# A change to a kernel

A Trainium2 kernel in raw Bass. Each change is traced through the code before it is run; then its result is given, and at the end why.

## The inputs

From the reference program:

~~~python
kernel_name = 'mk_decoder_preln_d1_seqx_r4_9e4102'
~~~

The reference program's inputs, by name, type and shape:

~~~text
x: float32 [4, 512, 512]
ctx_2048: float32 [4, 512, 512]
L0_attn_W_qkv: float32 [8192, 512]
L0_attn_W_z: float32 [4096, 512]
L0_attn_W_b: float32 [32, 512]
L0_attn_W_a: float32 [32, 512]
L0_attn_conv_w: float32 [8192, 1, 4]
L0_attn_dt_bias: float32 [32]
L0_attn_A_log: float32 [32]
L0_attn_norm_w: float32 [128]
L0_attn_W_out: float32 [512, 4096]
L0_ffn_w1: float32 [2048, 512]
L0_ffn_w2: float32 [512, 2048]
~~~

## The kernel

This version passes the check below. Parts that the changes do not touch are left out, as marked.

~~~python
import concourse.bass as bass
from concourse import mybir
from contextlib import ExitStack
import numpy as np
P = 128
B, T, HID = 4, 512, 512
HC = HID // P
NT = B * T // P
NC = T // P
NKH, NVH = 16, 32
G = 8
HG = NVH // G
KG = NKH // G
QKV = 2 * KG + HG
TAPS = 4
# ... lines 16 to 26 left out
C_ID, C_LE, C_GT, C_ONE, C_STRICT, C_SIGN1, C_LEVEL = range(7)
CONST_COLS = 6 * P + 64 * len(LEVELS)
def wait_apart(eng, reached, first, semaphore, value):
    value = eng.to_reg(value) if not isinstance(value, int) else value
    eng.wait_ge(reached, first)
    eng.wait_ge(semaphore, value)
def constants():
# ... lines 34 to 36 left out
    for s in LEVELS:
        j = np.arange(64)[None, :]
        even = (j // s) * 2 * s + j % s
        tables.append((p == even) * 1.0 - (p // s == even // s + 1) * 1.0)
    return np.concatenate([np.asarray(a, np.float32) for a in tables], axis=1)
def build(nc, x, ctx, wqkv, wz, wab, convw, dtb, alog, normw, wout, w1, w2, consts, out, upto=3):
    xT_dram = nc.dram_tensor("xT_scratch", [B, P, HC * T], F32).ap()
    with ExitStack() as whole:
# ... lines 45 to 53 left out
        else:
            with nc.semaphore("dbg") as s_out, nc.Block() as block:
                @block.sync
                def _(sp):
                    sp.dma_start(out.rearrange("b (c p) h -> p (b c) h", p=P), xacc[:, :, :]).then_inc(s_out, 16)
                    sp.wait_ge(s_out, 16)
def prepare(nc, x, wab, dtb, alog, consts, xT_dram, xacc, con, scal):
    with ExitStack() as ctx:
        def sb(name, shape, dt=F32):
            return ctx.enter_context(nc.sbuf_tensor(name, shape, dt))
        def sem(name):
            return ctx.enter_context(nc.semaphore(name))
# ... lines 66 to 79 left out
        s_u, s_abs, s_exp, s_ln, s_na, s_sp, s_ea, s_b1, s_gate, s_cum, s_ec = (
            sem("a_" + n) for n in ("u", "abs", "exp", "ln", "na", "sp", "ea", "b1", "gate", "cum", "ec"))
        block = ctx.enter_context(nc.Block())
        @block.sync
        def _(sp):
# ... lines 85 to 98 left out
        def _(dve):
# ... lines 100 to 115 left out
            dve.tensor_tensor(u[:, :, :], raw[:, :, NVH:2 * NVH],
                              dtb_sb[:, :].unsqueeze(1).to_broadcast([P, NT, NVH]), ALU.add).then_inc(s_u, 1)
# ... lines 118 to 123 left out
            dve.tensor_tensor(scal[:, GLOG, :, :], soft[:, :, :],
                              nega[:, :].unsqueeze(1).to_broadcast([P, NT, NVH]), ALU.mult).then_inc(s_gate, 1)
# ... lines 126 to 130 left out
        def _(pool):
# ... lines 132 to 140 left out
        def _(pe):
# ... lines 142 to 144 left out
            with pe.Fori(0, B) as b:
# ... lines 146 to 155 left out
                for j in range(NC):
                    pe.wait_ge(s_xts, b * NC + (j + 1))
                    for k in range(HC):
                        last = pe.matmul(ps_ab[:, j * 64:(j + 1) * 64], xts[:, k, j * P:(j + 1) * P],
                                         wab_sb[:, k, :], start=(k == 0), stop=(k == HC - 1))
                last.then_inc(s_ab, 1)
            pe.wait_ge(s_gate, 2)
            for i, m in enumerate((C_LE, C_ONE, C_GT)):
# ... lines 164 to 166 left out
        def _(act):
            act.wait_ge(s_w, 48)
            act.activation(nega[:, :], alog_sb[:, :], ACT.Exp).then_inc(s_ea, 1)
            with act.Fori(0, B) as b:
                act.wait_ge(s_store, b * 16)
                act.wait_ge(s_ab, b)
                for j in range(NC):
                    act.wait_ge(s_tr, b * NC + (j + 1))
                    act.activation(xts[:, :, j * P:(j + 1) * P],
                                   ps_t[j % 2][:, :].rearrange("p (k n) -> p k n", k=HC), ACT.Copy).then_inc(s_xts, 1)
                act.wait_ge(s_ab, b + 1)
                act.activation(raw[:, bass.ds(b * NC, NC), :],
                               ps_ab[:, 0:NC * 64].rearrange("p (j n) -> p j n", j=NC), ACT.Copy).then_inc(s_raw, 1)
            act.wait_ge(s_raw, B)
            act.activation(eb[:, :, :], raw[:, :, 0:NVH], ACT.Exp, scale=-1.0).then_inc(s_exp, 1)
# ... lines 182 to 184 left out
            act.activation(soft[:, :, :], absu[:, :, :], ACT.Exp, scale=-1.0).then_inc(s_exp, 1)
            act.wait_ge(s_exp, 2)
            act.activation(absu[:, :, :], soft[:, :, :], ACT.Ln, bias=1.0).then_inc(s_ln, 1)
            for i, kind in enumerate((EG, EGC, EGCG)):
                act.wait_ge(s_cum, i + 1)
# ... lines 190 to 202 stand in the diff
    with ExitStack() as ctx:
        def sb(name, shape, dt=F32):
            return ctx.enter_context(nc.sbuf_tensor(name, shape, dt))
        sems = {}
        def sem(name):
            if name not in sems:
                sems[name] = ctx.enter_context(nc.semaphore("b_" + name))
            return sems[name]
        wqkv_sb = sb("wqkv_sb", [P, HC, QKV * P])
        wz_sb = sb("wz_sb", [P, HC, HG * P])
        wout_sb = sb("wout_sb", [P, HG, HID])
        cw = sb("cw", [P, QKV, TAPS])
        nw = sb("nw", [P, 1])
        xt = sb("xt", [P, HC, T])
# ... lines 217 to 219 left out
        cv = sb("cv", [P, 4, T])
        th = sb("th", [P, 2, T])
        kqT = sb("kqT", [P, 2, KG, T])
        vT = sb("vT", [P, HG, T])
        ktm = sb("ktm", [P, KG, NC, P])
        V = sb("V", [P, NC, HG, P])
        ss = sb("ss", [P, 2, NC, KG])
        ssm = sb("ssm", [P, 2, NC, KG])
        kn, knh = sb("kn", [P, NC, KG]), sb("knh", [P, NC, KG])
        kr2, rq = sb("kr2", [P, NC, KG]), sb("rq", [P, NC, KG])
        br2, br2e = sb("br2", [P, NC, HG]), sb("br2e", [P, NC, HG])
        gle = sb("gle", [P, 2, HG, P])
        D = sb("D", [P, NC, HG, P])
# ... lines 233 to 239 stand in the diff
        dP, dS = sb("dP", [P, HG, P]), sb("dS", [P, HG, P])
        S = sb("S", [P, HG, P])
        qs = sb("qs", [P, HG, P])
        y = sb("y", [P, 2, HG, P])
        yn = sb("yn", [P, HG, P])
        yT = sb("yT", [P, 2, HG, P])
        junk = sb("junk", [P, 4, P], BF16)
# ... lines 247 to 260 stand in the diff
        def over_heads(ap):
# ... lines 262 to 277 stand in the diff
        def at(eng, name, it, per, n):
            eng.wait_ge(sem(name), it * per + n)
# ... lines 280 to 285 stand in the diff
        @block.sync
        def _(sp):
            sp.dma_start(nw[:, :], normw).then_inc(sem("norm_in"), 16)
            with sp.Fori(0, G) as g:
                wait_apart(sp, sem("norm_in"), 16, sem("free_v"), g * (B * freed("v", NU - 1)) + freed("v", UNIT["z", NC - 1]))
                sp.dma_start(wqkv_sb[:, :, :].rearrange("p a n -> p (a n)"),
# ... lines 292 to 294 left out
                sp.dma_start(cw[:, :, :].rearrange("p a n -> p (a n)"),
                             convw[bass.ds(g, 1)].rearrange("a p n -> (a p) n")).then_inc(sem("w_in"), 16)
                sp.dma_start(xt[:, :, :].rearrange("p a n -> p (a n)"), xT_dram[0]).then_inc(sem("x_in"), 16)
                wait_apart(sp, sem("norm_in"), 16, sem("free_v"), g * (B * freed("v", NU - 1)) + freed("v", UNIT["out", NC - 1]))
                sp.dma_start(wout_sb[:, :, :].rearrange("p a n -> p (a n)"),
                             wout[bass.ds(g, 1)].rearrange("a p n -> (a p) n")).then_inc(sem("wo_in"), 16)
                with sp.Fori(1, B) as b:
                    was_read_before(sp, "v", g * B + b, "z", NC - 1)
                    sp.dma_start(xt[:, :, :].rearrange("p a n -> p (a n)"),
                                 xT_dram[bass.ds(b, 1)].rearrange("a p n -> (a p) n")).then_inc(sem("x_in"), 16)
# ... lines 305 to 326 stand in the diff
            def output(g, it, c):
                fill(pe, it, "out", c)
                pe.wait_ge(sem("wo_in"), (g + 1) * 16)
                was_read(pe, "a", it, "yT", c)
                for h in range(HG):
                    last = pe.matmul(slot("out", c)[:, :], yT[:, c % 2, h, :], wout_sb[:, h, :],
                                     start=(h == 0), stop=(h == HG - 1))
                last.then_inc(unit_full, 1)
            def y_to_channels(it, c):
                fill(pe, it, "yT", c)
                at(pe, "yn", it, NC, c + 1)
                for h in range(HG):
                    last = pe.transpose(slot("yT", c)[:, h * P:(h + 1) * P], yn[:, h, :], ident)
                last.then_inc(unit_full, 1)
            with pe.Fori(0, G) as g:
# ... lines 342 to 373 stand in the diff
                                at(pe, "first", it, NC, c + 1)
# ... lines 375 to 389 stand in the diff
                        wait_apart(pe, sem("w_in"), 48, sem("Tnew"), it * nl + nl - NC + c + 1)
                        for h in range(HG):
                            for o in (0, 64):
                                last = pe.matmul(lev(c)[o + 32:o + 64, h, 0:32], NTm[o:o + 32, c, h, o + 32:o + 64],
                                                 Tm[o:o + 32, c, h, o:o + 32], start=True, stop=True)
                        last.then_inc(sem("Y32_full"), 1)
                    for c in range(NC):
                        wait_apart(pe, sem("w_in"), 48, sem("Xnew"), it * nl + nl - NC + c + 1)
                        at(pe, "Y32", it, NC, c + 1)
                        for h in range(HG):
                            for o in (0, 64):
                                pe.matmul(lev(c)[o + 32:o + 64, h, 0:32], Xm[o + 32:o + 64, c, h, o + 32:o + 64],
                                          Yc[o + 32:o + 64, c, h, 0:32], start=True, stop=True)
                                last = pe.matmul(lev(c)[o:o + 32, h, 32:64], Yc[o + 32:o + 64, c, h, 0:32],
                                                 Xm[o + 32:o + 64, c, h, o + 32:o + 64], start=True, stop=True)
                        last.then_inc(sem("T32_full"), 1)
# ... lines 406 to 418 stand in the diff
                        tok = slice(c * P, (c + 1) * P)
                        if c > 0:
                            for i, (p, full) in enumerate(((pKS, "KS_full"), (pQS, "QS_full"))):
                                for n in range(KG):
# ... lines 423 to 425 left out
                                    last = pe.matmul(p[:, n * 256:(n + 1) * 256], kqT[:, i, n, tok],
# ... lines 427 to 429 left out
                        else:
                            was_read(pe, "v", it, "tv", HG - 1)
                        at(pe, "X64", it, NC, c + 1)
                        for h in range(HG):
                            if c > 0:
                                at(pe, "R", it, HG * (NC - 1), HG * (c - 1) + h + 1)
# ... lines 436 to 443 stand in the diff
                                at(pe, "X64", it, NC, 2)
                            for n in range(KG):
                                last = pe.matmul(pSU[:, n * 256:(n + 1) * 256], ktm[:, n, c, :],
                                                 dS[:, 2 * n:2 * n + 2, :].rearrange("p h n -> p (h n)"),
                                                 start=True, stop=True)
                            last.then_inc(sem("SU_full"), 1)
# ... lines 450 to 460 stand in the diff
        @block.scalar
        def _(act):
# ... lines 463 to 470 stand in the diff
                filled(act, it, "yT", c)
                act.activation(yT[:, c % 2, :, :].rearrange("p h n -> p (h n)"), slot("yT", c)[:, :], ACT.Copy,
                               scale=nw[:, 0:1]).then_inc(sem("free_a"), 1)
            act.activation(junk[:, 0, 0:1], con[:, 0:1], ACT.Copy).then_inc(sem("free_a"), freed("a", NU - 1))
            act.wait_ge(sem("norm_in"), 16)
            with act.Fori(0, G) as g:
# ... lines 477 to 525 stand in the diff
                        for o in (0, 64):
                            act.activation(Tm[o + 32:o + 64, c, :, o:o + 32], lev(c)[o + 32:o + 64, :, 0:32], ACT.Copy)
                            last = act.activation(Xm[o:o + 32, c, :, o + 32:o + 64], lev(c)[o:o + 32, :, 32:64], ACT.Copy)
# ... lines 529 to 543 stand in the diff
                            last.then_inc(sem("qs"), 1)
                        if c > 0:
# ... lines 546 to 549 left out
                        for h in range(HG):
                            last = act.activation(dP[:, h, :], pF[:, h * P:(h + 1) * P], ACT.Copy,
                                                  scale=br2[:, c, h:h + 1])
                        last.then_inc(sem("dP"), 1)
                        if c > 0:
                            y_by_channel(it, c - 1)
                    square_y(it, NC - 1)
# ... lines 557 to 562 stand in the diff
            def conv(it, n):
                was_read(dve, "a", it, "proj", n)
                for j in range(1, TAPS):
                    if j > 1:
                        at(dve, "taps", it, QKV * (TAPS - 2), n * (TAPS - 2) + j - 1)
                    o = cv[:, n % 4, j:T]
                    ins = dve.scalar_tensor_tensor(o, slot("proj", n)[:, 0:T - j], cw[:, n, TAPS - 1 - j:TAPS - j], o,
# ... lines 570 to 572 left out
                ins.then_inc(sem("free_v"), 1)
            def silu(it, n):
                at(dve, "tanh", it, QKV, n + 1)
                o = kqT[:, 0, n, :] if n < KG else kqT[:, 1, n - KG, :] if n < 2 * KG else vT[:, n - 2 * KG, :]
                dve.scalar_tensor_tensor(o, th[:, n % 2, :], 1.0, cv[:, n % 4, :], ALU.add, ALU.mult)\
                   .then_inc(sem("silu"), 1)
            def gate(it, c):
# ... lines 580 to 585 stand in the diff
                filled(dve, it, "out", c)
                row = xacc[:, bass.ds(b * NC + c, 1), :].rearrange("p a h -> p (a h)")
                was_read_before(dve, "v", it, "out", c)
                dve.tensor_tensor(row, slot("out", c)[:, :], row, ALU.add).then_inc(sem("free_v"), 1)
            dve.wait_ge(sem("w_in"), 48)
            with dve.Fori(0, G) as g:
# ... lines 592 to 626 stand in the diff
                                      Xm[:, c, :, :].rearrange("p h n -> p (h n)")).then_inc(sem("first"), 1)
                    for li, s in enumerate(LEVELS):
# ... lines 629 to 635 stand in the diff
                                          Tm[:, c, :, :].rearrange("p h n -> p (h n)")).then_inc(sem("Xnew"), 1)
                    for c in range(NC):
                        if c > 0:
                            at(dve, "KS_full", it, NC - 1, c)
                            for h in range(HG):
                                dve.scalar_tensor_tensor(R[:, h, :], pKS[:, h * P:(h + 1) * P], neg_eg[:, c, h:h + 1],
                                                         V[:, c, h, :], ALU.mult, ALU.add).then_inc(sem("R"), 1)
# ... lines 643 to 648 left out
                            dve.tensor_copy(S[:, :, :].rearrange("p h n -> p (h n)"), pSU[:, :]).then_inc(sem("S"), HG)
                        elif c < NC - 1:
# ... lines 651 to 654 left out
                                   .then_inc(sem("S"), 1)
                        yc = y[:, c % 2, :, :].rearrange("p h n -> p (h n)")
# ... lines 657 to 668 stand in the diff
        @block.gpsimd
        def _(pool):
            def per_head(ap):
                return ap.unsqueeze(2).to_broadcast([P, HG, P])
            le, strict, one, sign1 = (over_heads(cst(i)) for i in (C_LE, C_STRICT, C_ID, C_SIGN1))
            pool.wait_ge(sem("exponents"), 2)
            pool.wait_ge(sem("free_v"), 1)
# ... lines 676 to 682 stand in the diff
                    wait_apart(pool, sem("exponents"), 1, sem("cur"), it * KINDS + KINDS)
                    pool.tensor_scalar(neg_eg[:, :, :], cur[:, EG, :, :], -1.0, None, ALU.mult).then_inc(sem("neg"), 1)
                    for c in range(NC):
                        if c >= 2:
                            filled(pool, it, "D", c - 2)
                        pool.tensor_tensor(gle[:, c % 2, :, :], le, per_head(cur[:, GLOG, c, :]), ALU.mult)\
                            .then_inc(sem("gle"), 1)
                    for c in range(NC):
                        was_read(pool, "a", it, "D", c)
                        pool.tensor_tensor(D[:, c, :, :], D[:, c, :, :], le, ALU.mult).then_inc(sem("D"), 1)
                    for c in range(NC):
                        at(pool, "D", it, NC, c + 1)
                        pool.tensor_tensor(NTm[:, c, :, :], D[:, c, :, :], strict, ALU.mult).then_inc(sem("NTs"), 1)
                    wait_apart(pool, sem("exponents"), 1, sem("square"), it * SQUARES + 2 * KG * NC)
                    pool.tensor_scalar(ssm[:, :, :, :], ss[:, :, :, :], 4e-24, None, ALU.max).then_inc(sem("ssm"), 1)
                    at(pool, "ssm", it, 1, 1)
                    def power(out, i, e):
                        return pool.tensor_tensor(out[:, :, :], ssm[:, i, :, :],
                                                  e[:, 0:1].unsqueeze(2).to_broadcast([P, NC, KG]), ALU.pow)
# ... lines 702 to 705 left out
                    pool.tensor_tensor(br2[:, :, :].rearrange("p c (g e) -> p c g e", g=KG),
                                       cur[:, BETA, :, :].rearrange("p c (g e) -> p c g e", g=KG),
                                       kr2[:, :, :].unsqueeze(3).to_broadcast([P, NC, KG, 2]), ALU.mult)\
                        .then_inc(sem("br2"), 1)
                    wait_apart(pool, sem("exponents"), 1, sem("powers"), it * 3 + 2)
                    pool.tensor_scalar(knh[:, :, :], kn[:, :, :], 0.5, None, ALU.mult).then_inc(sem("kscale"), 1)
# ... lines 712 to 714 left out
                    for c in range(NC):
                        at(pool, "NTs", it, NC, c + 1)
                        pool.tensor_tensor(NTm[:, c, :, :], NTm[:, c, :, :], per_head(br2[:, c, :]), ALU.mult)\
                            .then_inc(sem("NTb"), 1)
                    for c in range(NC):
                        at(pool, "NT_raw", it, NC, c + 1)
                        pool.tensor_tensor(NTm[:, c, :, :], NTm[:, c, :, :], one, ALU.add).then_inc(sem("NT"), 1)
                        at(pool, "NT", it, NC, c + 1)
                        pool.tensor_tensor(Xm[:, c, :, :], NTm[:, c, :, :], sign1, ALU.mult).then_inc(sem("X2"), 1)
                    at(pool, "powers", it, 3, 3)
                    for c in range(NC):
                        was_read(pool, "v", it, "z", c)
                        z4 = zs[:, c, :].rearrange("p (g n) -> p g n", g=KG)
                        pool.tensor_tensor(z4, z4, rq[:, c, :].unsqueeze(2).to_broadcast([P, KG, 2 * P]), ALU.mult)\
                            .then_inc(sem("zs"), 1)
                    for c in range(NC):
                        wait_apart(pool, sem("exponents"), 1, sem("square"), it * SQUARES + 2 * KG * NC + HG * (c + 1))
# ... lines 732 to 739 left out
def cross_and_ffn(nc, ctx, w1, w2, xacc, con, out):
# ... lines 741 to 743 left out
    with ExitStack() as stack:
        def sb(name, shape, dt=F32):
            return stack.enter_context(nc.sbuf_tensor(name, shape, dt))
        sems = {}
        def sem(name):
            if name not in sems:
                sems[name] = stack.enter_context(nc.semaphore("c_" + name))
            return sems[name]
# ... lines 752 to 756 left out
        def bank(name, dt=F32):
            return stack.enter_context(nc.psum_tensor(name, [P, 2048 // (2 if dt == BF16 else 4)], dt))
        def at(eng, name, t, per, n):
            eng.wait_ge(sem(name), t * per + n)
        with ExitStack() as ws:
# ... lines 762 to 769 left out
            pt = [ws.enter_context(nc.psum_tensor(f"c_pt{i}", [P, 1024], BF16)) for i in range(2)]
# ... lines 771 to 776 left out
            def _(sp):
# ... lines 778 to 783 left out
            def _(dve):
# ... lines 785 to 821 left out
            def _(pe):
# ... lines 823 to 840 left out
            def _(act):
                for second, base in ((False, 0), (True, NB)):
                    with act.Fori(base, base + NB) as i:
                        at(act, "spread_full", i, 1, 1)
                        j = i - base
                        if second:
                            act.activation(sw2[:, bass.ds(j * P, P)], psc[:, 0:P], ACT.Copy).then_inc(sem("spread"), 1)
# ... lines 848 to 850 left out
                        for half in range(2):
                            at(act, "wt_full", i, 2, half + 1)
                            src = pt[half][:, :].rearrange("p (r k n) -> p r k n", r=2, k=HC)
# ... lines 854 to 863 left out
        with ExitStack() as ts:
            def tb(name, shape, dt=F32):
                return ts.enter_context(nc.sbuf_tensor(name, shape, dt))
            def tbank(name, dt=F32):
                return ts.enter_context(nc.psum_tensor(name, [P, 1024 if dt == BF16 else 512], dt))
# ... lines 869 to 905 left out
            def _(sp):
# ... lines 907 to 917 left out
            def _(pe):
                def attend(t):
# ... lines 920 to 926 left out
                    def scores(u):
                        e, j = divmod(u, HC)
                        at(pe, "P", t, UN, max(u - 1, 0))
                        rows = slice(64 * e, 64 * e + 64)
# ... lines 931 to 983 left out
            def _(act):
# ... lines 985 to 999 left out
                                       accum_out=esum[:, u:u + 1]).then_inc(sem("P"), 1)
# ... lines 1001 to 1004 left out
                def feed(t):
# ... lines 1006 to 1008 left out
                    for n in range(NB):
                        at(act, "h", t, NB, n + 1)
                        act.activation(hh[:, n * 512:(n + 1) * 512], h[:, n * 512:(n + 1) * 512], ACT.Square,
                                       scale=float(np.sqrt(0.044715))).then_inc(sem("hsq"), 1)
# ... lines 1013 to 1022 left out
            def _(pool):
# ... lines 1024 to 1035 left out
            def _(dve):
                def norm(t, st, mv, rs, dst, n, done):
# ... lines 1038 to 1041 left out
                    dve.tensor_scalar(dst[:, :], row(xacc, t), mv[:, 0:1], rs[:, 0:1], ALU.subtract, ALU.mult)\
                        .then_inc(sem(done), 1)
# ... lines 1044 to 1079 left out
                def feed(t):
# ... lines 1081 to 1085 left out
                    for n in range(NB):
                        cols = slice(n * 512, (n + 1) * 512)
# ... lines 1088 to 1090 left out
                    for n in range(NB):
                        cols = slice(n * 512, (n + 1) * 512)
# ... lines 1093 to 1095 left out
                    for n in range(NB):
                        cols = slice(n * 512, (n + 1) * 512)
# ... lines 1098 to 1111 left out
def lay_out(i):
# ... lines 1113 to 1116 left out
    rows = []
# ... lines 1118 to 1123 left out
    cw = a["L0_attn_conv_w"][:, 0, :]
# ... lines 1125 to 1146 left out
~~~

## The check

Each version is built for the chip and then run in the instruction-level simulator with its race detector on. The run must end, and the outputs must be finite and agree with the reference within bounds. A version can fail by a data race, a semaphore race, a deadlock, NaN or inf, wrong values, a read of memory that it has not written, or a refusal by the build. The simulator fills memory that was never written with NaN and refuses most reads of bytes that still belong to an earlier tile.

## Change 1, to the kernel above

~~~diff
--- before.py
+++ after.py
@@ -190,13 +190,16 @@
                 act.activation(scal[:, kind, :, :].rearrange("p a n -> p (a n)"), ps_g[i][:, :],
                                ACT.Exp).then_inc(s_ec, 1)
             act.wait_ge(s_ec, 3)
-UNITS = ([("D", c, "a") for c in range(NC)] + [("proj", n, "av") for n in range(QKV)]
-         + [("tk", n, "v") for n in range(KG)] + [("tq", n, "s") for n in range(KG)]
-         + [("z", c, "av") for c in (0, 1)] + [("kq", c, "v") for c in range(NC)]
-         + [("z", c, "av") for c in (2, 3)] + [("tv", n, "v") for n in range(HG)]
-         + [(k, c, r) for c in range(NC) for k, r in (("yT", "a"), ("out", "v"))])
+UNITS = ([("proj", 0, "av"), ("proj", 1, "av")] + [("D", c, "a") for c in range(NC)]
+         + [("proj", n, "av") for n in (2, 3, 4)] + [("tk", n, "v") for n in range(KG)]
+         + [("proj", 5, "av")] + [("tq", n, "s") for n in range(KG)]
+         + [("proj", 6, "av"), ("proj", 7, "av"), ("z", 0, "av")] + [("kq", c, "v") for c in range(NC)]
+         + [("z", c, "av") for c in (1, 2, 3)] + [("tv", n, "v") for n in range(HG)])
+NFIRST = len(UNITS)
+UNITS += [(k, c, r) for c in range(NC) for k, r in (("yT", "a"), ("out", "v"))]
 NU = len(UNITS)
 UNIT = {(k, n): i for i, (k, n, _) in enumerate(UNITS)}
+BANK = [u % 4 for u in range(NFIRST)] + [u % 2 for u in range(NU - NFIRST)]
 def freed(reader, u):
     return sum(reader in r for _, _, r in UNITS[:u + 1])
 def delta_net(nc, wqkv, wz, convw, normw, wout, xT_dram, xacc, con, scal):
@@ -233,7 +236,7 @@
         NTm = sb("NTm", [P, NC, HG, P])
         Tm = sb("Tm", [P, NC, HG, P])
         Xm = sb("Xm", [P, NC, HG, P])
-        Yc = sb("Yc", [P, NC, HG, 64])
+        Yc = sb("Yc", [P, NC, HG + 1, 64])
         zt = sb("zt", [P, 2, HG * P])
         zs = sb("zs", [P, NC, HG * P])
         R = sb("R", [P, HG, P])
@@ -247,14 +250,14 @@
         ssy, msy, ry = sb("ssy", [P, NC, HG]), sb("msy", [P, NC, HG]), sb("ry", [P, NC, HG])
         def bank(name):
             return ctx.enter_context(nc.psum_tensor(name, [P, 512], F32))
-        A = [bank("A0"), bank("A1")]
+        A = [bank(f"A{i}") for i in range(4)]
         L = [bank(f"L{c}") for c in range(NC)]
-        pKS, pQS = bank("pKS"), bank("pQS")
+        pKS, pQS = A[2], A[3]
         pF, pSU, pO = L[0], L[1], L[2]
         def slot(kind, n):
-            return A[UNIT[kind, n] % 2]
-        def lev(c, cols=256):
-            return L[c][:, 0:cols].rearrange("p (h n) -> p h n", h=HG)
+            return A[BANK[UNIT[kind, n]]]
+        def lev(c):
+            return L[c][:, :].rearrange("p (h n) -> p h n", h=HG)
         SQUARES = 2 * KG * NC + HG * NC
         def cst(i):
             return con[:, i * P:(i + 1) * P]
@@ -262,16 +265,18 @@
             return ap.unsqueeze(1).to_broadcast([P, HG, P])
         def even(M, c, s):
             return M[:, c, :, :].rearrange("p h (k two s) -> p h k two s", two=2, s=s)[:, :, :, 0, :]
+        def Y4(c, rows=slice(0, P)):
+            return Yc[rows, c, 0:HG, :]
         unit_full = sem("unit_full")
         def fill(pe, it, kind, n):
             u = UNIT[kind, n]
-            prev = (u - 2) % NU
+            prev = next(p % NU for p in range(u - 1 + NU, u - 1, -1) if BANK[p % NU] == BANK[u])
             for r in UNITS[prev][2]:
                 if r == "s":
                     squared = NC * (KG + UNITS[prev][1] + 1)
                     pe.wait_ge(sem("square"), it * SQUARES + squared)
                     continue
-                done = freed(r, prev) + (freed(r, NU - 1) if u >= 2 else 0)
+                done = freed(r, prev) + (freed(r, NU - 1) if prev < u else 0)
                 pe.wait_ge(sem("free_" + r), it * freed(r, NU - 1) + done)
         def filled(eng, it, kind, n):
             eng.wait_ge(unit_full, it * NU + (UNIT[kind, n] + 1))
@@ -280,6 +285,11 @@
         def was_read(eng, reader, it, kind, n):
             per = freed(reader, NU - 1)
             eng.wait_ge(sem("free_" + reader), it * per + (per + freed(reader, UNIT[kind, n])))
+        def y_written(eng, it, c):
+            if c == 0:
+                at(eng, "O_read", it, NC, 1)
+            else:
+                at(eng, "y", it, NC - 1, c)
         def was_read_before(eng, reader, it, kind, n):
             eng.wait_ge(sem("free_" + reader), it * freed(reader, NU - 1) + freed(reader, UNIT[kind, n]))
         block = ctx.enter_context(nc.Block())
@@ -305,22 +315,35 @@
         @block.tensor
         def _(pe):
             ident = cst(C_ID)
-            def projections(it):
-                at(pe, "x_in", it, 16, 16)
-                for n in range(QKV):
-                    fill(pe, it, "proj", n)
-                    for k in range(HC):
-                        last = pe.matmul(slot("proj", n)[:, :], wqkv_sb[:, k, n * P:(n + 1) * P], xt[:, k, :],
-                                         start=(k == 0), stop=(k == HC - 1))
-                    last.then_inc(unit_full, 1)
+            pe.wait_ge(sem("tail"), 1)
+            def projection(it, n):
+                fill(pe, it, "proj", n)
+                for k in range(HC):
+                    last = pe.matmul(slot("proj", n)[:, :], wqkv_sb[:, k, n * P:(n + 1) * P], xt[:, k, :],
+                                     start=(k == 0), stop=(k == HC - 1))
+                last.then_inc(unit_full, 1)
+            def exponents(it, c):
+                fill(pe, it, "D", c)
+                at(pe, "gle", it, NC, c + 1)
+                pe.matmul(slot("D", c)[:, :], cst(C_GT), gle[:, c % 2, :, :].rearrange("p h n -> p (h n)"),
+                          start=True, stop=True).then_inc(unit_full, 1)
+            def products(it, c):
+                fill(pe, it, "kq", c)
+                for n in range(KG):
+                    last = pe.matmul(slot("kq", c)[:, n * 256:(n + 1) * 256].rearrange("p (a t) -> p a t", a=2),
+                                     kqT[:, 0, n, c * P:(c + 1) * P], kqT[:, :, n, c * P:(c + 1) * P],
+                                     start=True, stop=True)
+                last.then_inc(unit_full, 1)
             def gate_z(it, c):
                 fill(pe, it, "z", c)
                 for k in range(HC):
                     last = pe.matmul(slot("z", c)[:, :], xt[:, k, c * P:(c + 1) * P], wz_sb[:, k, :],
                                      start=(k == 0), stop=(k == HC - 1))
                 last.then_inc(unit_full, 1)
-            def to_tokens(it, kind, n, src):
+            def to_tokens(it, kind, n):
                 fill(pe, it, kind, n)
+                src = vT[:, n, :] if kind == "tv" else kqT[:, int(kind == "tq"), n, :]
+                at(pe, "silu", it, QKV, {"tk": 0, "tq": KG, "tv": 2 * KG}[kind] + n + 1)
                 for c in range(NC):
                     last = pe.transpose(slot(kind, n)[:, c * P:(c + 1) * P], src[:, c * P:(c + 1) * P], ident)
                 last.then_inc(unit_full, 1)
@@ -342,32 +365,18 @@
                 wait_apart(pe, sem("w_in"), 48, sem("w_in"), (g + 1) * 48)
                 with pe.Fori(0, B) as b:
                     it = g * B + b
-                    for c in range(NC):
-                        fill(pe, it, "D", c)
-                        at(pe, "gle", it, NC, c + 1)
-                        pe.matmul(slot("D", c)[:, :], cst(C_GT), gle[:, c % 2, :, :].rearrange("p h n -> p (h n)"),
-                                  start=True, stop=True).then_inc(unit_full, 1)
-                    projections(it)
-                    for n in range(KG):
-                        at(pe, "silu", it, QKV, n + 1)
-                        to_tokens(it, "tk", n, kqT[:, 0, n, :])
-                    for n in range(KG):
-                        at(pe, "silu", it, QKV, KG + n + 1)
-                        to_tokens(it, "tq", n, kqT[:, 1, n, :])
-                    gate_z(it, 0)
-                    gate_z(it, 1)
-                    for c in range(NC):
-                        fill(pe, it, "kq", c)
-                        for n in range(KG):
-                            last = pe.matmul(slot("kq", c)[:, n * 256:(n + 1) * 256].rearrange("p (a t) -> p a t", a=2),
-                                             kqT[:, 0, n, c * P:(c + 1) * P], kqT[:, :, n, c * P:(c + 1) * P],
-                                             start=True, stop=True)
-                        last.then_inc(unit_full, 1)
-                    gate_z(it, 2)
-                    gate_z(it, 3)
-                    for n in range(HG):
-                        at(pe, "silu", it, QKV, 2 * KG + n + 1)
-                        to_tokens(it, "tv", n, vT[:, n, :])
+                    at(pe, "x_in", it, 16, 16)
+                    for kind, n, _ in UNITS[:NFIRST]:
+                        if kind == "proj":
+                            projection(it, n)
+                        elif kind == "D":
+                            exponents(it, n)
+                        elif kind == "z":
+                            gate_z(it, n)
+                        elif kind == "kq":
+                            products(it, n)
+                        else:
+                            to_tokens(it, kind, n)
                     for li, s in enumerate(LEVELS):
                         for c in range(NC):
                             if li == 0:
@@ -375,15 +384,15 @@
                             else:
                                 at(pe, "Tnew", it, NC * len(LEVELS), (li - 1) * NC + c + 1)
                             for h in range(HG):
-                                last = pe.matmul(lev(c)[:, h, :].rearrange("p (k s) -> p k s", s=s), NTm[:, c, h, :],
-                                                 even(Tm, c, s)[:, h], start=True, stop=True)
+                                last = pe.matmul(lev(c)[:, h, :], NTm[:, c, h, :], Tm[:, c, h, :], start=True, stop=True)
                             last.then_inc(sem("Y_full"), 1)
                         for c in range(NC):
                             at(pe, "Y", it, NC * len(LEVELS), li * NC + c + 1)
                             if li > 0:
                                 at(pe, "Xnew", it, NC * len(LEVELS), (li - 1) * NC + c + 1)
                             for h in range(HG):
-                                last = pe.matmul(lev(c)[:, h, :], Xm[:, c, h, :], Yc[:, c, h, :], start=True, stop=True)
+                                rhs = Yc[:, c, h:h + 2, :].rearrange("p a n -> p (a n)")
+                                last = pe.matmul(lev(c)[:, h, :], Xm[:, c, h, :], rhs, start=True, stop=True)
                             last.then_inc(sem("T_full"), 1)
                     nl = NC * len(LEVELS)
                     for c in range(NC):
@@ -406,13 +415,13 @@
                     for c in range(NC):
                         wait_apart(pe, sem("w_in"), 48, sem("T32"), it * NC + c + 1)
                         for h in range(HG):
-                            last = pe.matmul(lev(c)[64:128, h, :], NTm[0:64, c, h, 64:128], Tm[0:64, c, h, 0:64],
+                            last = pe.matmul(lev(c)[64:128, h, 0:64], NTm[0:64, c, h, 64:128], Tm[0:64, c, h, 0:64],
                                              start=True, stop=True)
                         last.then_inc(sem("Y64_full"), 1)
                     for c in range(NC):
                         wait_apart(pe, sem("w_in"), 48, sem("Y64"), it * NC + c + 1)
                         for h in range(HG):
-                            last = pe.matmul(lev(c)[0:64, h, :], Yc[64:128, c, h, :], Xm[64:128, c, h, 64:128],
+                            last = pe.matmul(lev(c)[0:64, h, 0:64], Yc[64:128, c, h, :], Xm[64:128, c, h, 64:128],
                                              start=True, stop=True)
                         last.then_inc(sem("X64_full"), 1)
                     for c in range(NC):
@@ -436,8 +445,6 @@
                             rhs = R[:, h, :] if c > 0 else V[:, 0, h, :]
                             last = pe.matmul(pF[:, h * P:(h + 1) * P], Xm[:, c, h, :], rhs, start=True, stop=True)
                         last.then_inc(sem("F_full"), 1)
-                        if c > 0:
-                            y_to_channels(it, c - 1)
                         if c < NC - 1:
                             at(pe, "dS", it, NC - 1, c + 1)
                             if c == 0:
@@ -450,11 +457,14 @@
                         at(pe, "dP", it, NC, c + 1)
                         if c == 0:
                             at(pe, "X64", it, NC, NC)
+                        else:
+                            at(pe, "O_read", it, NC, c)
                         for h in range(HG):
                             last = pe.matmul(pO[:, h * P:(h + 1) * P], D[:, c, h, :], dP[:, h, :],
                                              start=True, stop=True)
                         last.then_inc(sem("O_full"), 1)
                         if c > 0:
+                            y_to_channels(it, c - 1)
                             output(g, it, c - 1)
                     y_to_channels(it, NC - 1)
                     output(g, it, NC - 1)
@@ -463,8 +473,27 @@
             def square(it, m, in_, total):
                 at(act, "square", it, SQUARES, max(m - 3, 0))
                 return act.activation(junk[:, m % 4, :], in_, ACT.Square, accum_out=total).then_inc(sem("square"), 1)
+            def last_tap(it, n):
+                filled(act, it, "proj", n)
+                at(act, "silu", it, QKV, max(n - 3, 0))
+                act.activation(cv[:, n % 4, :], slot("proj", n)[:, :], ACT.Copy, scale=cw[:, n, 3:4])\
+                    .then_inc(sem("free_a"), 1)
+            def tanh_of_sum(it, n):
+                was_read(act, "v", it, "proj", n)
+                if n >= 2:
+                    at(act, "silu", it, QKV, n - 1)
+                act.activation(th[:, n % 2, :], cv[:, n % 4, :], ACT.Tanh, scale=0.5).then_inc(sem("tanh"), 1)
+            def squares(it, kind, n):
+                if kind == "tk":
+                    was_read(act, "v", it, kind, n)
+                else:
+                    filled(act, it, kind, n)
+                i = int(kind == "tq")
+                for c in range(NC):
+                    src = ktm[:, n, c, :] if kind == "tk" else slot(kind, n)[:, c * P:(c + 1) * P]
+                    square(it, (i * KG + n) * NC + c, src, ss[:, i, c, n:n + 1])
             def square_y(it, c):
-                at(act, "y", it, NC, c + 1)
+                y_written(act, it, c)
                 for h in range(HG):
                     square(it, 4 * KG * 2 + HG * c + h, y[:, c % 2, h, :], ssy[:, c, h:h + 1])
             def y_by_channel(it, c):
@@ -477,49 +506,34 @@
                 act.wait_ge(sem("w_in"), (g + 1) * 48)
                 with act.Fori(0, B) as b:
                     it = g * B + b
-                    for c in range(NC):
-                        filled(act, it, "D", c)
-                        act.activation(D[:, c, :, :].rearrange("p h n -> p (h n)"), slot("D", c)[:, :],
-                                       ACT.Exp).then_inc(sem("free_a"), 1)
-                    for n in range(QKV + 1):
-                        if n < QKV:
-                            filled(act, it, "proj", n)
-                            if n >= 4:
-                                at(act, "silu", it, QKV, n - 3)
-                            else:
-                                at(act, "silu", it, QKV, 0)
-                            act.activation(cv[:, n % 4, :], slot("proj", n)[:, :], ACT.Copy,
-                                           scale=cw[:, n, 3:4]).then_inc(sem("free_a"), 1)
-                        if n > 0:
-                            was_read(act, "v", it, "proj", n - 1)
-                            if n >= 3:
-                                at(act, "silu", it, QKV, n - 2)
-                            act.activation(th[:, (n - 1) % 2, :], cv[:, (n - 1) % 4, :], ACT.Tanh,
-                                           scale=0.5).then_inc(sem("tanh"), 1)
-                    for kind, i in (("tk", 0), ("tq", 1)):
-                        for n in range(KG):
-                            if kind == "tk":
-                                was_read(act, "v", it, kind, n)
-                            else:
-                                filled(act, it, kind, n)
-                            for c in range(NC):
-                                src = ktm[:, n, c, :] if kind == "tk" else slot(kind, n)[:, c * P:(c + 1) * P]
-                                square(it, (i * KG + n) * NC + c, src,
-                                       ss[:, i, c, n:n + 1])
-                    for c in range(NC):
-                        filled(act, it, "z", c)
-                        if c >= 2:
-                            was_read(act, "v", it, "z", c - 2)
-                        act.activation(zt[:, c % 2, :], slot("z", c)[:, :], ACT.Tanh, scale=0.5).then_inc(sem("free_a"), 1)
+                    for kind, n, _ in UNITS[:NFIRST]:
+                        if kind == "D":
+                            filled(act, it, "D", n)
+                            act.activation(D[:, n, :, :].rearrange("p h n -> p (h n)"), slot("D", n)[:, :],
+                                           ACT.Exp).then_inc(sem("free_a"), 1)
+                        elif kind == "proj":
+                            last_tap(it, n)
+                            if n > 0:
+                                tanh_of_sum(it, n - 1)
+                        elif kind in ("tk", "tq"):
+                            squares(it, kind, n)
+                        elif kind == "z":
+                            if n == 0:
+                                tanh_of_sum(it, QKV - 1)
+                            filled(act, it, "z", n)
+                            if n >= 2:
+                                was_read(act, "v", it, "z", n - 2)
+                            act.activation(zt[:, n % 2, :], slot("z", n)[:, :], ACT.Tanh, scale=0.5)\
+                                .then_inc(sem("free_a"), 1)
                     for li, s in enumerate(LEVELS):
                         for c in range(NC):
                             at(act, "T_full", it, NC * len(LEVELS), li * NC + c + 1)
-                            act.activation(even(Tm, c, s), lev(c).rearrange("p h (k s) -> p h k s", s=s),
+                            act.activation(even(Tm, c, s), lev(c)[:, :, 0:64].rearrange("p h (k s) -> p h k s", s=s),
                                            ACT.Copy).then_inc(sem("Tnew"), 1)
                     for c in range(NC):
                         at(act, "Y32_full", it, NC, c + 1)
                         for o in (32, 96):
-                            last = act.activation(Yc[o:o + 32, c, :, 0:32], lev(c)[o:o + 32, :, 0:32], ACT.Copy, scale=-1.0)
+                            last = act.activation(Y4(c, slice(o, o + 32))[:, :, 0:32], lev(c)[o:o + 32, :, 0:32], ACT.Copy, scale=-1.0)
                         last.then_inc(sem("Y32"), 1)
                     for c in range(NC):
                         at(act, "T32_full", it, NC, c + 1)
@@ -529,15 +543,15 @@
                         last.then_inc(sem("T32"), 1)
                     for c in range(NC):
                         at(act, "Y64_full", it, NC, c + 1)
-                        act.activation(Yc[64:128, c, :, :], lev(c)[64:128], ACT.Copy, scale=-1.0).then_inc(sem("Y64"), 1)
+                        act.activation(Y4(c, slice(64, P)), lev(c)[64:128, :, 0:64], ACT.Copy, scale=-1.0).then_inc(sem("Y64"), 1)
                     for c in range(NC):
                         at(act, "X64_full", it, NC, c + 1)
-                        act.activation(Xm[0:64, c, :, 64:128], lev(c)[0:64], ACT.Copy).then_inc(sem("X64"), 1)
+                        act.activation(Xm[0:64, c, :, 64:128], lev(c)[0:64, :, 0:64], ACT.Copy).then_inc(sem("X64"), 1)
                     for c in range(NC):
                         if c > 0:
                             at(act, "QS_full", it, NC - 1, c)
                             if c > 1:
-                                at(act, "ysum", it, NC - 1, c - 1)
+                                at(act, "O_read", it, NC, c)
                             for h in range(HG):
                                 last = act.activation(qs[:, h, :], pQS[:, h * P:(h + 1) * P], ACT.Copy,
                                                       scale=cur[:, EG, c, h:h + 1])
@@ -557,6 +571,7 @@
                     y_by_channel(it, NC - 1)
         @block.vector
         def _(dve):
+            dve.memset(Yc[:, :, HG, :], 0.0).then_inc(sem("tail"), 1)
             dve.memset(half[:, :], 0.5).then_inc(sem("exponents"), 1)
             dve.memset(mhalf[:, :], -0.5).then_inc(sem("exponents"), 1)
             dve.memset(mone[:, :], -1.0).then_inc(sem("free_v"), freed("v", NU - 1))
@@ -580,6 +595,16 @@
                 was_read(dve, "a", it, "z", c)
                 dve.scalar_tensor_tensor(zs[:, c, :], zt[:, c % 2, :], 1.0, slot("z", c)[:, :], ALU.add, ALU.mult)\
                    .then_inc(sem("free_v"), 1)
+            def attention(it, c):
+                filled(dve, it, "kq", c)
+                at(dve, "NTb", it, NC, c + 1)
+                kq = slot("kq", c)[:, :].rearrange("p (g a t) -> p g a t", g=KG, a=2)
+                nt = NTm[:, c, :, :].rearrange("p (g e) t -> p g e t", g=KG)
+                pt = D[:, c, :, :].rearrange("p (g e) t -> p g e t", g=KG)
+                dve.tensor_tensor(nt, kq[:, :, 0:1, :].to_broadcast([P, KG, 2, P]), nt, ALU.mult)\
+                   .then_inc(sem("NT_raw"), 1)
+                dve.tensor_tensor(pt, kq[:, :, 1:2, :].to_broadcast([P, KG, 2, P]), pt, ALU.mult)\
+                   .then_inc(sem("free_v"), 1)
             def per_head(ap):
                 return ap.unsqueeze(2).to_broadcast([P, HG, P])
             def add_output(it, b, c):
@@ -592,35 +617,27 @@
                 wait_apart(dve, sem("w_in"), 48, sem("w_in"), (g + 1) * 48)
                 with dve.Fori(0, B) as b:
                     it = g * B + b
-                    for n in range(QKV + 1):
-                        if n < QKV:
+                    for kind, n, _ in UNITS[:NFIRST]:
+                        if kind == "proj":
                             conv(it, n)
-                        if n > 0:
-                            silu(it, n - 1)
-                    for n in range(KG):
-                        filled(dve, it, "tk", n)
-                        dve.tensor_copy(ktm[:, n, :, :].rearrange("p c n -> p (c n)"), slot("tk", n)[:, :])\
-                           .then_inc(sem("free_v"), 1)
-                    gate(it, 0)
-                    gate(it, 1)
-                    for c in range(NC):
-                        filled(dve, it, "kq", c)
-                        at(dve, "NTb", it, NC, c + 1)
-                        kq = slot("kq", c)[:, :].rearrange("p (g a t) -> p g a t", g=KG, a=2)
-                        nt = NTm[:, c, :, :].rearrange("p (g e) t -> p g e t", g=KG)
-                        pt = D[:, c, :, :].rearrange("p (g e) t -> p g e t", g=KG)
-                        dve.tensor_tensor(nt, kq[:, :, 0:1, :].to_broadcast([P, KG, 2, P]), nt, ALU.mult)\
-                           .then_inc(sem("NT_raw"), 1)
-                        dve.tensor_tensor(pt, kq[:, :, 1:2, :].to_broadcast([P, KG, 2, P]), pt, ALU.mult)\
-                           .then_inc(sem("free_v"), 1)
-                    gate(it, 2)
-                    gate(it, 3)
-                    at(dve, "kscale", it, 1, 1)
-                    for n in range(HG):
-                        filled(dve, it, "tv", n)
-                        dve.tensor_tensor(V[:, :, n, :], slot("tv", n)[:, :].rearrange("p (c v) -> p c v", c=NC),
-                                          knh[:, :, n // 2].unsqueeze(2).to_broadcast([P, NC, P]), ALU.mult)\
-                           .then_inc(sem("free_v"), 1)
+                            if n > 0:
+                                silu(it, n - 1)
+                        elif kind == "tk":
+                            filled(dve, it, "tk", n)
+                            dve.tensor_copy(ktm[:, n, :, :].rearrange("p c n -> p (c n)"), slot("tk", n)[:, :])\
+                                .then_inc(sem("free_v"), 1)
+                        elif kind == "z":
+                            if n == 0:
+                                silu(it, QKV - 1)
+                            gate(it, n)
+                        elif kind == "kq":
+                            attention(it, n)
+                        elif kind == "tv":
+                            at(dve, "kscale", it, 1, 1)
+                            filled(dve, it, "tv", n)
+                            dve.tensor_tensor(V[:, :, n, :], slot("tv", n)[:, :].rearrange("p (c v) -> p c v", c=NC),
+                                              knh[:, :, n // 2].unsqueeze(2).to_broadcast([P, NC, P]), ALU.mult)\
+                               .then_inc(sem("free_v"), 1)
                     for c in range(NC):
                         at(dve, "X2", it, NC, c + 1)
                         dve.transpose(Tm[:, c, :, :].rearrange("p h n -> p (h n)"),
@@ -629,7 +646,8 @@
                         sign = con[:, 6 * P + li * 64:6 * P + (li + 1) * 64].unsqueeze(1).to_broadcast([P, HG, 64])
                         for c in range(NC):
                             at(dve, "Y_full", it, NC * len(LEVELS), li * NC + c + 1)
-                            dve.tensor_tensor(Yc[:, c, :, :], lev(c), sign, ALU.mult).then_inc(sem("Y"), 1)
+                            dve.tensor_tensor(Y4(c), lev(c)[:, :, :].rearrange("p h (k two s) -> p h k two s", two=2, s=s)[:, :, :, 0, :],
+                                              sign.rearrange("p h (k s) -> p h k s", s=s), ALU.mult).then_inc(sem("Y"), 1)
                         for c in range(NC):
                             at(dve, "Tnew", it, NC * len(LEVELS), li * NC + c + 1)
                             dve.transpose(Xm[:, c, :, :].rearrange("p h n -> p (h n)"),
@@ -657,12 +675,12 @@
                         at(dve, "O_full", it, NC, c + 1)
                         at(dve, "zs", it, NC, c + 1)
                         if c == 0:
-                            dve.tensor_tensor(yc, pO[:, :], zs[:, c, :], ALU.mult).then_inc(sem("y"), 1)
+                            dve.tensor_tensor(yc, pO[:, :], zs[:, c, :], ALU.mult).then_inc(sem("O_read"), 1)
                         else:
                             at(dve, "qs", it, NC - 1, c)
                             dve.tensor_tensor(yc, pO[:, :], qs[:, :, :].rearrange("p h n -> p (h n)"), ALU.add)\
-                               .then_inc(sem("ysum"), 1)
-                            at(dve, "ysum", it, NC - 1, c)
+                               .then_inc(sem("O_read"), 1)
+                            at(dve, "O_read", it, NC, c + 1)
                             dve.tensor_tensor(yc, yc, zs[:, c, :], ALU.mult).then_inc(sem("y"), 1)
                             add_output(it, b, c - 1)
                     add_output(it, b, NC - 1)
@@ -676,7 +694,7 @@
             with pool.Fori(0, G) as g:
                 with pool.Fori(0, B) as b:
                     it = g * B + b
-                    at(pool, "y", it, NC, 0)
+                    at(pool, "y", it, NC - 1, 0)
                     for k in range(KINDS):
                         pool.tensor_copy(cur[:, k, :, :], scal[:, k, bass.ds(b * NC, NC), bass.ds(g * HG, HG)])\
                             .then_inc(sem("cur"), 1)
~~~

### Trace

1. The hunks in order.
 - UNITS is reordered. NFIRST and BANK are added: u % 4 for the first part, u % 2 for the yT/out tail.
 - Yc grows to HG+1 heads (1 KiB more per partition).
 - A becomes four banks, pKS and pQS alias A[2] and A[3], and `lev` becomes a whole bank [P, 4, 128].
 - `Y4` is added, `fill` takes the previous unit of the same bank, and `y_written` is added.
 - PE waits for `tail`, walks UNITS[:NFIRST], and issues full 128-column level matmuls. `y_to_channels(c-1)` moves after the O matmul, and an `O_read` wait is added.
 - ACT and DVE walk UNITS. `qs` waits on O_read.
 - DVE zeroes the Yc tail. `ysum`/`y` become `O_read` (NC per trip) and `y` (NC-1).
 - Pool's wait becomes `at(pool, "y", it, NC - 1, 0)`.

2. PSUM count: before, A0, A1, four L, pKS, pQS = 8 banks. After, four A and four L = 8.
 Unit indices:
 - proj0 0, proj1 1, D0..D3 2..5, proj2,3,4 6,7,8, tk0,tk1 9,10.
 - proj5 11, tq0,tq1 12,13, proj6,7 14,15, z0 16, kq0..3 17..20, z1,2,3 21..23, tv0..3 24..27.
 - NFIRST = 28; the tail is yT0 28, out0 29, up to out3 35. NU = 36.
 QKV = 4+4 = 8 matches.

3. `fill` by hand: the generator runs p from u+35 down to u, and takes the first p % 36 with the same bank.
 - u=0: p=35 is bank 1, p=34 (yT3) is bank 0, so prev = 34.
 - u=1: prev = 35. u=2: going down, 27 has bank 3 and 26 has bank 2, so prev = 26 (tv2). u=3: 27.
 - u=4: prev 0. u=28: p=63 → 27 (bank 3), 26, 25, 24 → bank 0, prev 24. u=29: 25. u=30: 28.
 `done` adds a full trip when prev < u. The counters are pre-credited with freed(NU-1) (`mone` memset; junk activation), so the first trip passes for prev > u and needs the current trip otherwise. Correct for "a" and "v".

4. Reader "s": tq0 at 12 and tq1 at 13. Who follows? Bank 0: 16 (z0), prev 12. Bank 1: 17 (kq0), prev 13. Both are in the same trip. The wait is square ≥ it*SQUARES + NC*(KG+n+1) = 12, 16. Square indices are (i*KG+n)*NC+c, so tk gives 0..7 and tq gives 8..15 in the new ACT order tk0, tk1, proj5, tq0, tq1. Order preserved.

5. Free counters assume increments in UNITS order.
 - ACT "a": proj, D, z, yT are executed in UNITS order. The tail yT order is c ascending.
 - DVE "v": proj, tk, z, kq, tv, out in UNITS order. out c-1 is interleaved in the tail, ascending.
 - The credit of freed("v", NU-1) is unchanged in form. The sp waits use UNIT["z", NC-1] = 23: reloading wqkv needs every proj (up to 15) and z read done, and z3 follows them all.
 xt and wz are also read only up to z3 on PE. Does wout reload wait cover "out", NC-1? Yes, index 35.

6. Do the engines deadlock through the new order? PE order against ACT and DVE:
 - ACT: proj0; proj1 then tanh(0), which needs conv0 on DVE. DVE conv0, conv1, silu0 (needs tanh0), fine. ACT D0..D3 then last_tap(2), tanh(1).
 - D banks: D0 and D1 use fresh banks 2,3; D2 needs bank 0 proj0 av; D3 needs proj1 v (conv1), fine. D needs gle from Pool; Pool's gle 2,3 wait filled D0,D1, fine.
 - last_tap(n) waits silu ≥ n-3: for n=4 silu 1; silu lags conv by one on DVE, and conv3/silu2 precede conv4. Fine.
 - tk0 on PE (9) needs silu 1; tk1 silu 2. tq0 (12) needs silu 3, tq1 silu 4. proj5 is before, so DVE conv5 then silu4 is reached after tk copies. Good. The DVE tk1 copy needs unit 11, which PE fills after bank 2 (unit 6 proj2) is free. Good.
 - proj6, proj7, z0: ACT does last_tap(7), tanh(6), then tanh(7) at z0. tanh(7) needs conv7; DVE does conv7, silu6, silu7, gate(0). `tanh_of_sum(n)` waits silu n-1, and silu(6) is tanh_of_sum(7)'s reach of th: th slot 7%2=1 needs silu5 done, i.e. silu ≥ 6 = n-1. Right.
 - kq0..kq3: DVE waits NTb from Pool, which needs D, square of 16 (tk, tq done), gate-free. PE kq3 (20, bank 0) needs z0 (16) av; z1 (21, bank 1) needs kq0. tv0 (24) needs kq3 v. kscale from Pool comes before NTb's loop. Pool NT_raw waits follow; Pool zs waits was_read z c after. No cycle.
 - kqT for kq needs silu 4; tq1's wait covers k and q. PE holds that.

7. Has PE a race on x? `x_in` wait retained. ACT cw and DVE w_in waits remain.

8. pKS and pQS now alias A[2], A[3]. Who last used them? Units 26 (tv2), 27 (tv3), read by "v" only. PE writes KS for c=1 after the `c == 0` arm's `was_read(pe, "v", it, "tv", HG - 1)`, which covers both. On the next trip D0 (unit 2) and D1 (3) overwrite them while `fill` waits only on tv2/tv3 of the past trip. Are KS c=3 reads (DVE R) and QS c=3 reads (ACT qs) ordered first? PE waited R for c=3 itself before F, and qs c=3 precedes dP c=3 on ACT in queue, and PE waited `dP`, NC. It also waits `yn` for c=3, which needs y, which needs qs. Ordered on both paths.

9. Does moving `y_to_channels(c-1)` after O expose y, yn or pO?
 - y[c%2] at c=2 overwrites y of c=0. O_full for c=2 follows PE's `yn` ≥ it*4+1 wait inside the c=1 iteration, so Pool's read of y0 is done.
 - pO: O(c) waits O_read ≥ it*4+c, the read of c-1.
 - ACT does dP(c) before `y_by_channel(it, c - 1)`, so O(c) never depends on yT(c-1). No cycle.

10. Counts: O_read gains 4 per trip (c=0 plus three sums), y gains 3. `y_written(0)` waits it*4+1, `y_written(3)` it*3+3. qs at c=2 waits O_read 2, the read of qs at c=1. Pool's it*3 matches. Only DVE increments either. The lines 732 to 739 are left out, but Pool's printed wait on `square` there already follows y.

11. Level matmuls: Y now fills lev(c)[:, h, 0:128] from all of Tm, which the DVE transpose wrote in full. DVE picks the even blocks, the same columns that `even(Tm, c, s)` gave. T reads Yc[:, c, h:h+2] as 128 columns; columns 64..127 are head h+1, or for h=3 the zeroed tail, guarded by `pe.wait_ge(sem("tail"), 1)`. Only 0:64 is read out. PE leaves Yc before ACT rewrites it, since ACT waits Y32_full. Finite and discarded.

12. Is the operand shape of that DVE instruction a fault? The output `Y4(c)` is [P, 4, 64] and the inputs are [P, 4, 64/s, s]: 256 elements per partition each, in the same order. Streams by element count agree, and the Trainium skill's VectorE scalar-operand page asks that writes to dst match the pattern's count exactly, which holds. Whether the builder compares ranks is not printed, so a small risk of refusal remains.

13. SBUF grows 1 KiB. The printed buffers plus xacc (32 KiB), scal and con come to roughly 202 KiB against about 208 usable on the Trainium skill's SBUF page; some declarations are left out, so the total is only an estimate, with about 6 KiB to spare.

14. Weighing: bank reuse, the A[2]/A[3] alias, the cross-engine order and the renamed counters all close. The riskiest new access is KS/QS in the ring banks, closed by `was_read(pe, "v", it, "tv", HG - 1)` on entry and the `R`, `dP` and `yn` waits on exit. The remaining doubt is the rank mismatch of step 12. A pass is the forecast.

Verdict before the run: it passes the check (chance of passing: 80 in 100).

### Result

The version passed the check.

## Why change 1 passed

A near version failed with a data race:

~~~text
RaceCondition: Single-core race (core 0)
READ(Yc) without proper synchronization with prior op WRITE(Yc) which is DVE instruction #115, but this READ is only synchronized with DVE instructions through #114.
Prior Instruction I-1996 : DVE TensorTensor wait:S[b_Y_full]>=R[DVE_tmp_1781] out=[dt.float32@Yc_set+256:[[1088, 128], [1, 256]]] in=[dt.float32@L1_set:[[512, 128], [4, 128], [1, 2]], dt.float32@con_set+768:[[1024, 128], [0, 4], [1, 64]]] op=AluOpType.mult  update:S[b_Y]++1
[cut]
~~~

From that version to this one (the hunks that bear on the fault; 2 others are left out):

~~~diff
--- before.py
+++ after.py
@@ -237,5 +237,5 @@
         Tm = sb("Tm", [P, NC, HG, P])
         Xm = sb("Xm", [P, NC, HG, P])
-        Yc = sb("Yc", [P, NC * HG + 1, 64])
+        Yc = sb("Yc", [P, NC, HG + 1, 64])
         zt = sb("zt", [P, 2, HG * P])
         zs = sb("zs", [P, NC, HG * P])
@@ -267,5 +267,5 @@
             return M[:, c, :, :].rearrange("p h (k two s) -> p h k two s", two=2, s=s)[:, :, :, 0, :]
         def Y4(c, rows=slice(0, P)):
-            return Yc[rows, c * HG:(c + 1) * HG, :]
+            return Yc[rows, c, 0:HG, :]
         unit_full = sem("unit_full")
         def fill(pe, it, kind, n):
@@ -392,5 +392,5 @@
                                 at(pe, "Xnew", it, NC * len(LEVELS), (li - 1) * NC + c + 1)
                             for h in range(HG):
-                                rhs = Yc[:, c * HG + h:c * HG + h + 2, :].rearrange("p a n -> p (a n)")
+                                rhs = Yc[:, c, h:h + 2, :].rearrange("p a n -> p (a n)")
                                 last = pe.matmul(lev(c)[:, h, :], Xm[:, c, h, :], rhs, start=True, stop=True)
                             last.then_inc(sem("T_full"), 1)
@@ -572,5 +572,5 @@
         @block.vector
         def _(dve):
-            dve.memset(Yc[:, NC * HG, :], 0.0).then_inc(sem("tail"), 1)
+            dve.memset(Yc[:, :, HG, :], 0.0).then_inc(sem("tail"), 1)
             dve.memset(half[:, :], 0.5).then_inc(sem("exponents"), 1)
             dve.memset(mhalf[:, :], -0.5).then_inc(sem("exponents"), 1)
~~~

The easiest place to break is the widened level matmul: `rhs = Yc[:, c, h:h + 2, :]` streams 128 columns, so head 3 also reads 64 columns behind its own data. In this version those are slot `HG` of the same chunk. They are zeroed once by `dve.memset(Yc[:, :, HG, :], 0.0)` and ordered by `pe.wait_ge(sem("tail"), 1)`. For heads 0 to 2 the second half is head h+1 of the same chunk, written by the same DVE instruction that the `Y` wait counts.

The near version packed the chunks with one slot at the very end, so head 3 of chunk c read head 0 of chunk c+1. The message fits: the prior write starts at `Yc_set+256`, which is 4 × 64 elements, the start of chunk 1. Its input is `L1`, and `con_set+768` marks the first level. The reader is not named; likely it is chunk 0's T matmul, whose wait for `li * NC + c + 1` covers the write through #114, while chunk 1's is #115.

The rule is the message's: a read must be ordered after the prior write of the same bytes. It holds although the extra output columns are discarded, since ACT takes only `lev(c)[:, :, 0:64]`. Any chip effect was not run.

The trace in hindsight. The forecast was right. One detail is false: step 6 says that the DVE tk1 copy needs unit 11, but by step 2 tk1 is unit 10 and unit 11 is proj5; 11 is the count that `filled` waits for, and the forecast does not turn on it. Step 11 decided the tested risk: it placed columns 64 to 127 in head h+1 or, for h=3, in the zeroed tail, and named the `tail` wait. It did not spell out that head h+1 comes from the same counted write. Step 14 ranked KS/QS as riskiest, a place the near run does not test. The pass settles step 12's rank doubt and shows that the buffers of step 13 fit; its total of 202 KiB rested partly on left-out declarations and stays an estimate. Steps 8, 9 and 10 lean on the left-out Pool lines for `yn`, and step 8 also on partly omitted KS/QS lines. Recounted: NFIRST 28, NU 36, `fill` predecessors, square waits 12 and 16, and O_read 4 and y 3 per trip agree with the code.

To carry over. When a matmul operand is widened past its own data, check which instruction writes the extra columns and whether the reader's wait covers that write, even if the resulting columns are discarded.
